# A change to a kernel

A Trainium2 kernel in raw Bass. Each change is traced through the code before it is run; then its result is given, and at the end why.

## The inputs

From the reference program:

~~~python
kernel_name = 'mk_decoder_preln_d1_seqx_r4_a3a8f2'
~~~

The reference program's inputs, by name, type and shape:

~~~text
x: float32 [4, 512, 256]
ctx_1024: float32 [4, 1024, 256]
L0_attn_Wq: float32 [256, 256]
L0_attn_Wk: float32 [256, 256]
L0_attn_Wv: float32 [256, 256]
L0_attn_q_gamma: float32 [16]
L0_attn_q_beta: float32 [16]
L0_attn_k_gamma: float32 [16]
L0_attn_k_beta: float32 [16]
L0_attn_Wo: float32 [256, 256]
L0_attn_bo: float32 [256]
L0_xattn_ln_g: float32 [256]
L0_xattn_ln_b: float32 [256]
L0_xattn_Wq: float32 [256, 1024]
L0_xattn_Wkv: float32 [256, 2048]
L0_xattn_Wm: float32 [256, 1024]
L0_xattn_Wo: float32 [1024, 256]
L0_xattn_bo: float32 [256]
L0_ffn_Wqkv: float32 [768, 256]
L0_ffn_bqkv: float32 [768]
L0_ffn_Wo: float32 [256, 256]
L0_ffn_bo: float32 [256]
L0_ffn_g1: float32 [256]
L0_ffn_be1: float32 [256]
L0_ffn_g2: float32 [256]
L0_ffn_be2: float32 [256]
L0_ffn_Wg: float32 [8, 256]
L0_ffn_W1: float32 [8, 256, 1024]
L0_ffn_b1: float32 [8, 1024]
L0_ffn_W2: float32 [8, 1024, 256]
L0_ffn_b2: float32 [8, 256]
~~~

## The kernel

This version passes the check below. Parts that the changes do not touch are left out, as marked.

~~~python
from contextlib import ExitStack
import numpy as np
import concourse.bass as bass
from concourse import mybir
F32 = mybir.dt.float32
F32R = mybir.dt.float32r
ALU = mybir.AluOpType
ACT = mybir.ActivationFunctionType
AX = mybir.AxisListType.X
ds = bass.ds
P = 128
B, S, D = 4, 512, 256
KT = D // P
TPB = S // P
NT = B * TPB
EPS = 1e-5
HA, DA = 16, 16
QUADS = HA // 4
NQ = B * QUADS
TRI = [0, 128, 384, 768]
TRI_KEYS = [0, 512, 896, 1152]
TRI_LEN = 1280
HB, DB = 16, 64
CTX = 1024
KEYS = S + CTX
TRI_BLOCKS = [[(0, 0), (0, 1), (0, 2), (0, 3)], [(1, 1), (1, 2), (1, 3)], [(2, 2), (2, 3), (3, 3)]]
KC = KEYS // 512
KEY_TILES = KEYS // P
PAIRS = HB // 2
CHUNKS = 27
NPROB = 4
UNITS = 2 * TPB
C_O, C_Y, C_ALL = 22, 29, 40
HC, DC = 4, 64
E, DF = 8, 1024
FT = DF // P
class Chain:
    def __init__(self, eng, sem, base, per, alone=None):
        self.alone = alone
        self.eng, self.sem, self.base, self.per, self.k = eng, sem, base, per, 0
    def link(self, ins):
        self.k += 1
        ins.then_inc(self.sem, 1)
        self.eng.wait_ge(self.sem, self.base + self.k + 1)
        if self.alone is not None:
            self.eng.sem_inc(self.alone, 1)
    def done(self):
        assert self.k == self.per, (self.k, self.per)
def build(nc, io, out, last_stage=3):
    top = ExitStack()
    with top:
        def sb(name, shape, dt=F32, ctx=top):
            return ctx.enter_context(nc.sbuf_tensor(name, shape, dt))
        def sem(name):
            return top.enter_context(nc.semaphore(name))
        ps = top.enter_context(nc.psum_tensor("ps", [P, 8, 512], F32))
        x_sb = sb("x_sb", [P, NT, D])
        ident = sb("ident", [P, P])
# ... lines 59 to 121 left out
        rinv = sb("rinv", [P, UNITS], ctx=ctx_b)
        oT = sb("oT", [P, S], ctx=ctx_b)
        ctx_b.close()
        yT = sb("yT", [P, KT, NT * P])
        y_sb = sb("y_sb", [P, NT, D])
        emask = sb("emask", [P, NT, E])
        g2 = sb("g2", [P, D])
        be2 = sb("be2", [P, D])
        ctx_c = ExitStack()
        wqkv_c = sb("wqkv_c", [P, KT, 3 * D], ctx=ctx_c)
        wo_c = sb("wo_c", [P, KT, D], ctx=ctx_c)
        wg_c = sb("wg_c", [P, KT, E], ctx=ctx_c)
# ... lines 134 to 141 left out
        prod2 = sb("prod2", [P, B, D], ctx=ctx_c)
# ... lines 143 to 148 left out
        yT_c = sb("yT_c", [P, KT, S], ctx=ctx_c)
        lg = sb("lg", [P, B, E], ctx=ctx_c)
        lgm = sb("lgm", [P, B], ctx=ctx_c)
        lge = sb("lge", [P, B, E], ctx=ctx_c)
        lgi = sb("lgi", [P, B], ctx=ctx_c)
        ctx_c.close()
        w1 = sb("w1", [P, 2, KT, DF])
        w2 = sb("w2", [P, 2, FT, D])
        b1 = sb("b1", [P, E, FT])
        b2 = sb("b2", [P, E, D])
        hT = sb("hT", [P, FT, S])
        moe_t = sb("moe_t", [P, 2, D])
        z = sb("z", [P, TPB, D])
        load_x = sem("load_x")
        load_a = sem("load_a")
        load_b = sem("load_b")
        load_c = sem("load_c")
        load_e = sem("load_e")
        stage_end = sem("stage_end")
        alone = sem("alone")
        const_set = sem("const_set")
        counters = []
        def counter(name):
            counters.append(sem(name))
            return counters[-1]
# ... lines 174 to 195 left out
        b_out, b_o, b_y, b_x = counter("b_out"), counter("b_o"), counter("b_y"), counter("b_x")
        c_qk_ps, c_dve, c_exp_in, c_exp = counter("c_qk_ps"), counter("c_dve"), counter("c_exp_in"), counter("c_exp")
        c_otr, c_oT, c_proj, c_var, c_rstd = counter("c_otr"), counter("c_oT"), counter("c_proj"), counter("c_var"), counter("c_rstd")
        c_ytr, c_yT, c_yTg, c_lg = counter("c_ytr"), counter("c_yT"), counter("c_yTg"), counter("c_lg")
        e_w, e_h_ps, e_h, e_o_ps, e_o, e_t = [counter("e_w0"), counter("e_w1")], counter("e_h_ps"), counter("e_h"), counter("e_o_ps"), counter("e_o"), counter("e_t")
        z_dve, z_var, z_rstd, z_out, stored = counter("z_dve"), counter("z_var"), counter("z_rstd"), counter("z_out"), counter("stored")
        block = top.enter_context(nc.Block())
        ENGINES = 5
        def end_stage(eng, n):
            eng.drain().then_inc(stage_end, 1)
            eng.wait_ge(stage_end, ENGINES * n)
        def cast(ap):
            return ap.bitcast(F32)
        def ln_stats(v, s, j, tiles, chained=1):
# ... lines 210 to 216 left out
            c.link(last)
            v.tensor_scalar(ve[:, :], mv[:, :, 1], EPS, None, ALU.add).then_inc(ln_var[s], 1)
            v.wait_ge(ln_rstd[s], j * chained + 2)
            if chained == 2:
                c.link(v.tensor_tensor(ve2[:, :], mv[:, :, 1], rstd[:, :], ALU.mult))
                c.link(v.tensor_tensor(ve2[:, :], ve2[:, :], rstd[:, :], ALU.mult))
                v.tensor_scalar(ve2[:, :], ve2[:, :], EPS, None, ALU.add).then_inc(ln_var[s], 1)
                v.wait_ge(ln_rstd[s], j * chained + 2 + 1)
                c.link(v.tensor_tensor(rstd[:, :], rstd[:, :], rstd2[:, :], ALU.mult))
# ... lines 226 to 233 left out
        def ln_power(g, s, j, chained=1):
            g.wait_ge(ln_var[s], j * chained + 2)
            if chained == 2:
                g.wait_ge(ln_xn[s], j + 1)
            g.tensor_tensor(rstd[:, :], ve[:, :], neg_half[:, 0:TPB], ALU.pow).then_inc(ln_rstd[s], 1)
            if chained == 2:
                g.wait_ge(ln_var[s], j * chained + 2 + 1)
                g.tensor_tensor(rstd2[:, :], ve2[:, :], neg_half[:, 0:TPB], ALU.pow).then_inc(ln_rstd[s], 1)
        def ln_transpose(pe, s, j, bank):
            pe.wait_ge(ln_xn[s], j + 2)
            for k in range(KT):
                for t in range(TPB):
                    last = pe.transpose(ps[:, bank + k, t * P:(t + 1) * P], xn[:, t, k * P:(k + 1) * P], ident[:, :])
                last.then_inc(ln_tr[s], 1)
        def row(ap, n):
            return ap.rearrange("(a n) -> a n", a=1).broadcast_to([P, n])
        @block.sync
        def _(sp):
            sp.dma_start(x_sb[:, :, :], io["x"].rearrange("(t p) d -> p t d", p=P)).then_inc(load_x, 16)
            sp.dma_start(ident[:, :], io["ident"]).then_inc(load_a, 16)
            sp.dma_start(mask[:, :], io["mask"]).then_inc(load_a, 16)
            sp.dma_start(wqkv_a[:, :, :], io["a_wqkv"].rearrange("(k p) n -> p k n", p=P)).then_inc(load_a, 16)
            sp.dma_start(rope_cos[:, :, :], io["cos"].rearrange("(t p) d -> p t d", p=P)).then_inc(load_a, 16)
            sp.dma_start(rope_sin[:, :, :], io["sin"].rearrange("(t p) d -> p t d", p=P)).then_inc(load_a, 16)
            sp.dma_start(gb[:, :, :].rearrange("p a d -> p (a d)"), row(io["gb"], 8 * DA)).then_inc(load_a, 16)
            sp.dma_start(bo_a[:, :], row(io["a_bo"], D)).then_inc(load_a, 16)
            for c in counters:
                sp.sem_inc(c, 1)
            sp.wait_ge(const_set, 1)
            for h in range(4):
                sp.dma_start(wo_a[32 * h:32 * h + DA, :, :],
                             io["a_wo"].rearrange("(g h d) n -> h d g n", h=4, d=DA)[h]).then_inc(load_a, 16)
            end_stage(sp, 1)
            if last_stage >= 2:
                sp.dma_start(lng[:, :], io["ln_g"]).then_inc(load_b, 16)
                sp.dma_start(lnb[:, :], io["ln_b"]).then_inc(load_b, 16)
                sp.dma_start(bo_b[:, :], row(io["b_bo"], D)).then_inc(load_b, 16)
                with sp.Fori(0, B * PAIRS) as i:
                    b = sp.snap(i // PAIRS)
                    hp = sp.snap(i % PAIRS)
                    sp.wait_ge(b_pq, i + 1)
                    for w_s, name in ((wq_s, "b_wq"), (wk_s, "b_wk"), (wm_s, "b_wm")):
                        sp.dma_start(w_s[:, :, :], io[name].rearrange("(k p) (h n) -> h p k n", p=P, n=P)[hp])\
                            .then_inc(b_w, 16)
                    sp.dma_start(memT[:, :, :], io["ctxT"].rearrange("b (k p) n -> b p k n", p=P)[b])\
                        .then_inc(b_w, 16)
                    sp.wait_ge(b_pv_ps, i + 1)
                    sp.dma_start(wv_s[:, :, :], io["b_wv"].rearrange("(k p) (h n) -> h p k n", p=P, n=P)[hp])\
                        .then_inc(b_wv, 16)
                    sp.wait_ge(b_y, i + 1)
                    sp.dma_start(wo_s[:, :], io["b_wo"].rearrange("(h p) n -> h p n", p=P)[hp]).then_inc(b_wo, 16)
            end_stage(sp, 2)
            if last_stage >= 3:
                for dst, src in ((wqkv_c, "c_wqkv"), (wo_c, "c_wo"), (wg_c, "c_wg")):
                    sp.dma_start(dst[:, :, :], io[src].rearrange("(k p) n -> p k n", p=P)).then_inc(load_c, 16)
                for dst, src, n in ((bqkv, "c_bqkv", 3 * D), (bo_c, "c_bo", D), (g1, "c_g1", D), (be1, "c_be1", D),
                                    (g2, "c_g2", D), (be2, "c_be2", D), (rank, "rank", E)):
                    sp.dma_start(dst[:, :], row(io[src], n)).then_inc(load_c, 16)
            end_stage(sp, 3)
            if last_stage >= 3:
                sp.dma_start(b1[:, :, :], io["b1"]).then_inc(load_e, 16)
                sp.dma_start(b2[:, :, :].rearrange("p e d -> p (e d)"), row(io["b2"], E * D)).then_inc(load_e, 16)
                with sp.Fori(0, E // 2) as i:
                    for q in range(2):
                        sp.wait_ge(e_o_ps, i * 32 + 1)
                        sp.dma_start(w1[:, q, :, :], io["w1"].rearrange("(i q) (k p) n -> i q p k n", q=2, p=P)[i, q])\
                            .then_inc(e_w[q], 16)
                        sp.dma_start(w2[:, q, :, :], io["w2"].rearrange("(i q) (f p) n -> i q p f n", q=2, p=P)[i, q])\
                            .then_inc(e_w[q], 16)
            outv = out.rearrange("(j t p) d -> j p t d", t=TPB, p=P)
            with sp.Fori(0, B) as j:
                sp.wait_ge(z_out, j + 2)
                sp.dma_start(outv[j], z[:, :, :]).then_inc(stored, 16)
            sp.wait_ge(stored, 16 * B + 1)
        @block.gpsimd
        def _(g):
# ... lines 310 to 314 left out
            def pool_rows(b, following):
# ... lines 316 to 328 left out
                g.tensor_tensor(x_sb[:, ds(b * TPB, TPB), :], x_sb[:, ds(b * TPB, TPB), :],
                                bo_a[:, :].unsqueeze(1).broadcast_to([P, TPB, D]), ALU.add).then_inc(bias_added[0], 1)
            ln_power(g, 0, 0)
            with g.Fori(0, B - 1) as b:
# ... lines 333 to 338 left out
                def normed(h):
                    g.wait_ge(a_rinv, n * 4 + h + 1 + 1)
                    g.sem_inc(alone, 1)
                    for qt in range(TPB):
                        pr = prob_a[:, h, TRI[qt]:TRI[qt] + (qt + 1) * P]
                        g.tensor_scalar(pr, pr, rinv_a[:, h, qt:qt + 1], 1.0, ALU.mult, ALU.mult)\
                            .then_inc(a_prob, 1)
# ... lines 346 to 368 left out
                            .then_inc(b_prob, 1)
            end_stage(g, 2)
            if last_stage >= 3:
                g.wait_ge(load_c, 160)
                with g.Fori(0, TPB) as p:
                    ln_power(g, 2, p)
                    g.wait_ge(ln_xn[2], p + 2)
                    g.wait_ge(c_var, p + 2)
                    g.tensor_tensor(rstd2[:, :], ve2[:, :], neg_half[:, 0:TPB], ALU.pow).then_inc(c_rstd, 1)
                    g.wait_ge(c_yT, (p + 1) * 2 + 1)
                    for s in range(B):
                        g.tensor_copy(yT[:, :, ds((s * TPB + p) * P, P)], yT_c[:, :, s * P:(s + 1) * P]).then_inc(c_yTg, 1)
            end_stage(g, 3)
            if last_stage >= 3:
                with g.Fori(0, B) as j:
                    g.wait_ge(z_var, j + 2)
                    g.tensor_tensor(rstd2[:, :], ve2[:, :], neg_half[:, 0:TPB], ALU.pow).then_inc(z_rstd, 1)
        @block.scalar
        def _(a):
            a.wait_ge(load_x, 16)
            def xnT_out(b):
                for k in range(KT):
                    a.wait_ge(ln_tr[0], b * KT + k + 1 + 1)
                    a.activation(xnT_a[:, k, :], ps[:, 6 + k, :], ACT.Copy).then_inc(ln_xnT[0], 1)
# ... lines 393 to 406 left out
            def high_parts(n, b, q):
                a.wait_ge(a_tr, n * 4 + 1)
                for c, (st, places) in enumerate(((q_st, (0, 2)), (k_st, (0, 1)))):
                    src = qkr[:, ds(b * TPB, TPB), ds(q * 64 + c * D, 64)].rearrange("p t (h d) -> p t h d", h=4)
                    for e in places:
                        a.activation(st[:, :, :, e * DA:(e + 1) * DA], src, ACT.Copy).then_inc(a_hi, 1)
            def T_out_act(n):
                a.wait_ge(a_tr, n * 4 + 1 + 1)
                a.activation(qT_a[:, 0, :], ps[:, 0, :], ACT.Copy).then_inc(a_T_act, 1)
                a.wait_ge(a_tr, n * 4 + 2 + 1)
                a.activation(kT_a[:, 0, :], ps[:, 1, :], ACT.Copy).then_inc(a_T_act, 1)
# ... lines 418 to 426 left out
            def pta_out(n, h):
                a.wait_ge(a_pt, n * 12 + 3 * h + 1 + 1)
                a.activation(probT_a[:, h, 0:512], ps[:, 6 + (3 + 3 * h) % 2, :], ACT.Copy).then_inc(a_pt_act, 1)
            def oT_out(n):
                a.wait_ge(a_pv, n + 1 + 1)
                a.activation(oT_a[:, :], ps[:, 6, :], ACT.Copy).then_inc(a_o, 1)
# ... lines 433 to 463 left out
                def exp(i, u):
                    a.wait_ge(b_max, i * UNITS + u + 1 + 1)
                    if u >= NPROB:
                        a.wait_ge(b_pt, i * CHUNKS + 3 * (u - NPROB) + 6 + 1)
                    a.activation(prob[:, u % NPROB, :], ps[:, 3 * (u % 2):3 * (u % 2) + 3, :], ACT.Exp,
                                 bias=nmax[:, u:u + 1], accum_out=rsum[:, u:u + 1]).then_inc(b_exp, 1)
                def v_out(i, c):
                    a.wait_ge(b_pt, i * CHUNKS + c + 1 + 1)
                    a.wait_ge(b_out, i + 1)
                    a.activation(v_b[:, 4 * c:4 * c + 4, :], ps[:, 6 + c % 2, :], ACT.Copy).then_inc(b_pt_act, 1)
                def pt_out(i, u):
                    for c in (0, 2):
                        a.wait_ge(b_pt, i * CHUNKS + 3 * (u + 1) + c + 1 + 1)
                        a.activation(probT[:, u // 4, 4 * c:4 * c + 4, (u % 4) * P:(u % 4 + 1) * P],
                                     ps[:, 6 + (3 * (u + 1) + c) % 2, :], ACT.Copy).then_inc(b_pt_act, 1)
# ... lines 479 to 488 left out
                def vf_out(n):
                    a.wait_ge(b_pv_ps, n + 1 + 1)
                    a.activation(kv_f[:, 3, :], ps[:, 5, :], ACT.Copy).then_inc(b_v_f, 1)
# ... lines 492 to 514 left out
            if last_stage >= 3:
                with a.Fori(0, TPB) as p:
# ... lines 517 to 522 left out
                    for k in range(KT):
                        a.wait_ge(c_otr, p * KT + k + 2)
                        a.activation(oT_c[:, k, :], ps[:, 6 + k, :], ACT.Copy).then_inc(c_oT, 1)
                    a.wait_ge(c_yTg, p * 4 + 1)
                    for k in range(KT):
                        a.wait_ge(c_ytr, p * KT + k + 2)
                        a.activation(yT_c[:, k, :], ps[:, 6 + k, :], ACT.Copy).then_inc(c_yT, 1)
            end_stage(a, 3)
            if last_stage >= 3:
                a.wait_ge(load_e, 32)
                with a.Fori(0, E // 2) as i:
                    for q in range(2):
                        with a.Fori(0, B) as c:
                            n = a.snap(i * 8 + q * 4 + c)
                            a.wait_ge(e_o_ps, n * 4 + 1)
                            for f in range(FT):
                                a.wait_ge(e_h_ps, n * FT + f + 2)
                                a.activation(hT[:, f, :], ps[:, f % 4, :], ACT.Relu,
                                             bias=b1[:, ds(i * 2 + q, 1), f]).then_inc(e_h, 1)
        @block.vector
        def _(v):
            v.wait_ge(load_a, 16 * 11)
# ... lines 545 to 551 left out
            full = [P, TPB, 2, DA]
            def table(dst, trig, r):
                return v.tensor_tensor(dst[:, :, :, :], trig[:, :, :].unsqueeze(2).broadcast_to(full),
                                       gb[:, 2 * r:2 * r + 2, :].unsqueeze(1).broadcast_to(full), ALU.mult)
# ... lines 556 to 593 left out
            def low_parts(n, b, q):
                for c2, (st, places) in enumerate(((q_st, (1, 3)), (k_st, (2, 3)))):
                    src = qkr[:, ds(b * TPB, TPB), ds(q * 64 + c2 * D, 64)].rearrange("p t (h d) -> p t h d", h=4)
                    v.wait_ge(a_hi, n * 4 + 2 * c2 + 1 + 1)
                    for e in places:
                        v.tensor_tensor(st[:, :, :, e * DA:(e + 1) * DA], src,
                                        cast(st[:, :, :, 0:DA]), ALU.subtract).then_inc(a_lo, 1)
            def T_out_dve(n):
                v.wait_ge(a_tr, n * 4 + 3 + 1)
                v.tensor_copy(qT_a[:, 1, :], ps[:, 2, :]).then_inc(a_T_dve, 1)
                v.wait_ge(a_tr, n * 4 + 4 + 1)
                v.tensor_copy(kT_a[:, 1, :], ps[:, 3, :]).then_inc(a_T_dve, 1)
            def maxes(n, h):
                v.wait_ge(a_s, n * 4 + h + 1 + 1)
                base = 3 * (h % 2)
                for qt in range(TPB):
                    bank, off = (base, TRI[qt]) if qt < 2 else (base + qt - 1, 0)
                    last = v.tensor_reduce(nmax_a[:, h, qt:qt + 1], ps[:, bank, off:off + (qt + 1) * P],
                                           AX, ALU.max, negate=True)
                last.then_inc(a_max, 1)
            def inverse(n, h):
                v.wait_ge(a_exp, n * 4 + h + 1 + 1)
                v.reciprocal(rinv_a[:, h, :], rsum_a[:, h, :]).then_inc(a_rinv, 1)
            def pta_out_dve(n, h):
                for j in (1, 2):
                    v.wait_ge(a_pt, n * 12 + 3 * h + j + 1 + 1)
                    v.tensor_copy(probT_a[:, h, 512 + 384 * (j - 1):512 + 384 * j],
                                  ps[:, 6 + (3 + 3 * h + j) % 2, 0:384]).then_inc(a_pt_dve, 1)
            def add_out(n, b):
                for half in range(2):
                    v.wait_ge(a_y, 2 * n + half + 1 + 1)
                    xb = x_sb[:, ds(b * TPB + 2 * half, 2), :]
                    v.tensor_tensor(xb, ps[:, 7 - half, :].rearrange("p (t n) -> p t n", n=D), xb, ALU.add)\
                        .then_inc(a_x, 1)
# ... lines 628 to 663 left out
                def rowmax(i, u):
                    v.wait_ge(b_s, i * UNITS + u + 1 + 1)
                    v.tensor_reduce(nmax[:, u:u + 1], ps[:, 3 * (u % 2):3 * (u % 2) + 3, :]
                                    .rearrange("p a n -> p (a n)"), AX, ALU.max, negate=True).then_inc(b_max, 1)
                def inverse_b(i, u):
                    v.wait_ge(b_exp, i * UNITS + u + 1 + 1)
                    v.reciprocal(rinv[:, u:u + 1], rsum[:, u:u + 1]).then_inc(b_rinv, 1)
                def v_out_dve(i):
                    v.wait_ge(b_pt, i * CHUNKS + 2 + 1)
                    v.wait_ge(b_out, i + 1)
                    v.tensor_copy(v_b[:, 4:8, :], ps[:, 7, :].rearrange("p (a n) -> p a n", a=4)).then_inc(b_pt_dve, 1)
                def pt_out_dve(i, u):
                    cc = 3 * (u + 1) + 1
                    v.wait_ge(b_pt, i * CHUNKS + cc + 1 + 1)
                    v.tensor_copy(probT[:, u // 4, 4:8, (u % 4) * P:(u % 4 + 1) * P],
                                  ps[:, 6 + cc % 2, :].rearrange("p (a n) -> p a n", a=4)).then_inc(b_pt_dve, 1)
# ... lines 680 to 721 left out
            if last_stage >= 3:
                v.wait_ge(load_c, 160)
                with v.Fori(0, TPB) as p:
# ... lines 725 to 763 left out
                    c.link(last)
                    v.tensor_scalar(ve2[:, :], mv[:, :, 1], EPS, None, ALU.add).then_inc(c_var, 1)
                    v.wait_ge(c_rstd, p + 2)
                    for t in range(B):
# ... lines 768 to 775 left out
                    c.link(v.tensor_copy(y_sb[:, :, :].rearrange("p (s q) d -> p q s d", s=B)[:, ds(p, 1), :, :]
                                         .rearrange("p a s d -> p (a s) d"), r_c[:, :, :]))
                    v.wait_ge(c_lg, p + 2)
                    c.link(v.tensor_copy(lg[:, :, :], ps[:, 4, 0:B * E].rearrange("p (s e) -> p s e", e=E)))
                    c.link(v.tensor_reduce(lgm[:, :], lg[:, :, :], AX, ALU.max))
# ... lines 781 to 789 left out
                    c.done()
            end_stage(v, 3)
            if last_stage >= 3:
                v.wait_ge(load_e, 32)
                with v.Fori(0, E // 2) as i:
                    for q in range(2):
                        with v.Fori(0, B) as c4:
                            n = v.snap(i * 8 + q * 4 + c4)
                            ex = v.snap(i * 2 + q)
                            for t in range(TPB):
                                v.wait_ge(e_o_ps, n * 4 + t + 2)
                                v.tensor_tensor(moe_t[:, t % 2, :], ps[:, 4 + t, 0:D],
                                                b2[:, ds(ex, 1), :].rearrange("p a d -> p (a d)"), ALU.add)\
                                    .then_inc(e_t, 1)
                                v.wait_ge(e_t, n * 4 + t + 2)
                                yt = y_sb[:, ds(c4 * TPB + t, 1), :].rearrange("p a d -> p (a d)")
                                v.scalar_tensor_tensor(yt, moe_t[:, t % 2, :],
                                                       emask[:, ds(c4 * TPB + t, 1), ds(ex, 1)].rearrange("p a e -> p (a e)"),
                                                       yt, ALU.mult, ALU.add).then_inc(e_o, 1)
                v.wait_ge(e_o, E * NT + 1)
                with v.Fori(0, B) as j:
                    c = Chain(v, z_dve, j * 5, 5, alone)
                    yt = lambda t: y_sb[:, j * TPB + t, :]
                    for t in range(TPB):
                        last = v.bn_stats(stats[:, t, :], yt(t))
                    c.link(last)
                    for t in range(TPB):
                        last = v.bn_aggr(mv[:, t, :], stats[:, t, :])
                    c.link(last)
                    v.tensor_scalar(ve2[:, :], mv[:, :, 1], EPS, None, ALU.add).then_inc(z_var, 1)
                    v.wait_ge(z_rstd, j + 2)
                    v.wait_ge(stored, j * 16 + 1)
# ... lines 822 to 829 left out
                    c.done()
                    v.tensor_tensor(z[:, :, :], z[:, :, :], x_sb[:, ds(j * TPB, TPB), :], ALU.add).then_inc(z_out, 1)
            else:
                with v.Fori(0, B) as j:
                    v.wait_ge(stored, j * 16 + 1)
                    v.tensor_copy(z[:, :, :], x_sb[:, ds(j * TPB, TPB), :]).then_inc(z_out, 1)
        @block.tensor
        def _(pe):
# ... lines 838 to 908 left out
            def out_a(n, q):
                pe.wait_ge(a_o, n + 1 + 1)
                for t in range(TPB):
                    last = pe.matmul(ps[:, 7 - t // 2, (t % 2) * D:(t % 2 + 1) * D], oT_a[:, t * P:(t + 1) * P],
                                     wo_a[:, ds(q, 1), :].rearrange("p a n -> p (a n)"), start=True, stop=True)
                    if t % 2:
                        last.then_inc(a_y, 1)
# ... lines 916 to 943 left out
                def project(bank, w_s, rhs):
                    for k in range(KT):
                        last = pe.matmul(ps[:, bank, :], w_s[:, k, :], rhs(k), start=k == 0, stop=k == KT - 1)
                    return last
                own = lambda n: lambda k: xnT[:, k, ds((n // PAIRS) * S, S)]
                def project_k(n):
                    pe.wait_ge(b_w, n * 64 + 64 + 1)
                    project(0, wk_s, own(n))
                    project(1, wm_s, lambda k: memT[:, k, 0:512])
                    project(2, wm_s, lambda k: memT[:, k, 512:1024]).then_inc(b_pk, 1)
                def project_q(n):
                    project(3, wq_s, own(n)).then_inc(b_pq, 1)
                def project_v(n):
                    pe.wait_ge(b_wv, n * 16 + 16 + 1)
                    project(5, wv_s, own(n)).then_inc(b_pv_ps, 1)
# ... lines 959 to 1030 left out
            if last_stage >= 3:
                pe.wait_ge(load_c, 160)
                with pe.Fori(0, TPB) as p:
# ... lines 1034 to 1046 left out
                    last.then_inc(c_qk_ps, 1)
                    pe.wait_ge(c_dve, p * C_ALL + C_O + 1)
                    for k in range(KT):
                        for t in range(B):
# ... lines 1051 to 1057 left out
                    last.then_inc(c_proj, 1)
                    pe.wait_ge(c_dve, p * C_ALL + C_Y + 1)
                    for k in range(KT):
                        for t in range(B):
                            last = pe.transpose(ps[:, 6 + k, t * P:(t + 1) * P], r_c[:, t, k * P:(k + 1) * P], ident[:, :])
                        last.then_inc(c_ytr, 1)
                    pe.wait_ge(c_yT, p * KT + 2 + 1)
                    for t in range(B):
                        for k in range(KT):
                            last = pe.matmul(ps[:, 4, t * E:(t + 1) * E], yT_c[:, k, t * P:(t + 1) * P], wg_c[:, k, :],
                                             start=k == 0, stop=k == KT - 1)
                    last.then_inc(c_lg, 1)
            end_stage(pe, 3)
            if last_stage >= 3:
                with pe.Fori(0, E // 2) as i:
                    for q in range(2):
                        pe.wait_ge(e_w[q], i * 32 + 32 + 1)
                        pe.sem_inc(alone, 1)
                        with pe.Fori(0, B) as c:
                            n = pe.snap(i * 8 + q * 4 + c)
                            for f in range(FT):
                                if f >= 4:
                                    pe.wait_ge(e_h, n * FT + f - 3 + 1)
                                for k in range(KT):
                                    last = pe.matmul(ps[:, f % 4, :], w1[:, q, k, f * P:(f + 1) * P],
                                                     yT[:, k, ds(c * S, S)], start=k == 0, stop=k == KT - 1)
                                last.then_inc(e_h_ps, 1)
                            pe.wait_ge(e_h, n * FT + FT + 1)
                            for t in range(TPB):
                                pe.wait_ge(e_t, n * 4 + 1)
                                for f in range(FT):
                                    last = pe.matmul(ps[:, 4 + t, 0:D], hT[:, f, t * P:(t + 1) * P], w2[:, q, f, :],
                                                     start=f == 0, stop=f == FT - 1)
                                last.then_inc(e_o_ps, 1)
def layout(inputs):
    a = {k: np.ascontiguousarray(np.asarray(v)) for k, v in inputs.items()}
    pos = np.arange(S, dtype=np.float32)[:, None]
    di = np.arange(0, DA, 2, dtype=np.float32) / np.float32(DA)
    theta = pos * np.exp(-di * np.float32(np.log(10000.0))).astype(np.float32)
    cos = np.repeat(np.cos(theta), 2, axis=1).astype(np.float32)
    sin = np.repeat(np.sin(theta), 2, axis=1).astype(np.float32)
    sign = np.concatenate([-np.ones(DA // 2), np.ones(DA // 2)]).astype(np.float32)
    turn = lambda w: np.concatenate([w[1::2], w[::2]])
    qg, qb, kg, kb = (a["L0_attn_" + n] for n in ("q_gamma", "q_beta", "k_gamma", "k_beta"))
    inner = HB * DB
    return {
        "x": a["x"].reshape(B * S, D),
        "ident": np.eye(P, dtype=np.float32),
        "mask": np.triu(np.full((P, P), -1e30, np.float32), 1),
        "cos": cos, "sin": sin * sign,
        "gb": np.concatenate([qg, kg, turn(qg), turn(kg), qb, kb, turn(qb), turn(kb)]),
        "a_wqkv": np.concatenate([a["L0_attn_Wq"].T, a["L0_attn_Wk"].T, a["L0_attn_Wv"].T], axis=1),
        "a_wo": a["L0_attn_Wo"].T, "a_bo": a["L0_attn_bo"],
        "ctxT": a["ctx_1024"].transpose(0, 2, 1),
        "ln_g": a["L0_xattn_ln_g"].reshape(KT, P).T, "ln_b": a["L0_xattn_ln_b"].reshape(KT, P).T, "b_bo": a["L0_xattn_bo"],
        "b_wq": a["L0_xattn_Wq"], "b_wk": a["L0_xattn_Wkv"][:, :inner], "b_wv": a["L0_xattn_Wkv"][:, inner:],
        "b_wm": a["L0_xattn_Wm"], "b_wo": a["L0_xattn_Wo"],
        "c_wqkv": a["L0_ffn_Wqkv"].T, "c_wo": a["L0_ffn_Wo"].T, "c_wg": a["L0_ffn_Wg"].T,
        "c_bqkv": a["L0_ffn_bqkv"], "c_bo": a["L0_ffn_bo"],
        "c_g1": a["L0_ffn_g1"], "c_be1": a["L0_ffn_be1"], "c_g2": a["L0_ffn_g2"], "c_be2": a["L0_ffn_be2"],
        "rank": np.arange(E, dtype=np.float32),
        "w1": a["L0_ffn_W1"], "b1": a["L0_ffn_b1"].reshape(E, FT, P).transpose(2, 0, 1), "w2": a["L0_ffn_W2"], "b2": a["L0_ffn_b2"].reshape(E * D),
    }
def kernel(**inputs):
    import concourse.bacc as _bacc
    from concourse.bass_utils import run_bass_kernel_spmd as _run
    nc = _bacc.Bacc("TRN2", target_bir_lowering=False, num_devices=1)
    arrays, io = {}, {}
    for name, v in layout(inputs).items():
        v = np.ascontiguousarray(v)
        arrays["in_" + name] = v
        io[name] = nc.dram_tensor("in_" + name, v.shape, mybir.dt.from_np(v.dtype), kind="ExternalInput").ap()
    out = nc.dram_tensor("out_0", (B * S, D), F32, kind="ExternalOutput").ap()
    build(nc, io, out)
    r = _run(nc, [arrays], core_ids=[0])
    return r.results[0]["out_0"].reshape(B, S, D)
~~~

## The check

Each version is built for the chip and then run in the instruction-level simulator with its race detector on. The run must end, and the outputs must be finite and agree with the reference within bounds. A version can fail by a data race, a semaphore race, a deadlock, NaN or inf, wrong values, a read of memory that it has not written, or a refusal by the build. The simulator fills memory that was never written with NaN and refuses most reads of bytes that still belong to an earlier tile.

## Change 1, to the kernel above

~~~diff
--- before.py
+++ after.py
@@ -34,6 +34,10 @@
 HC, DC = 4, 64
 E, DF = 8, 1024
 FT = DF // P
+MT = (B * S + E * (P - 1)) // P
+STEPS = MT - 1
+assert MT % 2 == 1
+X_W1, X_W2, X_B1, X_B2, X_ALL = 0, KT * DF, KT * DF + FT * D, KT * DF + FT * D + FT, KT * DF + FT * D + FT + D
 class Chain:
     def __init__(self, eng, sem, base, per, alone=None):
         self.alone = alone
@@ -122,11 +126,15 @@
         rinv = sb("rinv", [P, UNITS], ctx=ctx_b)
         oT = sb("oT", [P, S], ctx=ctx_b)
         ctx_b.close()
-        yT = sb("yT", [P, KT, NT * P])
         y_sb = sb("y_sb", [P, NT, D])
         emask = sb("emask", [P, NT, E])
         g2 = sb("g2", [P, D])
         be2 = sb("be2", [P, D])
+        zeros = sb("zeros", [P, D])
+        before = sb("before", [P, P])
+        ones = sb("ones", [P, P])
+        route_c = sb("route_c", [P, NT + E * E + MT])
+        lane = sb("lane", [P, 1])
         ctx_c = ExitStack()
         wqkv_c = sb("wqkv_c", [P, KT, 3 * D], ctx=ctx_c)
         wo_c = sb("wo_c", [P, KT, D], ctx=ctx_c)
@@ -152,12 +160,29 @@
         lge = sb("lge", [P, B, E], ctx=ctx_c)
         lgi = sb("lgi", [P, B], ctx=ctx_c)
         ctx_c.close()
-        w1 = sb("w1", [P, 2, KT, DF])
-        w2 = sb("w2", [P, 2, FT, D])
-        b1 = sb("b1", [P, E, FT])
-        b2 = sb("b2", [P, E, D])
-        hT = sb("hT", [P, FT, S])
-        moe_t = sb("moe_t", [P, 2, D])
+        wx = sb("wx", [P, 2, X_ALL])
+        b_w1 = lambda q: wx[:, q, X_W1:X_W2].rearrange("p (k n) -> p k n", n=DF)
+        b_w2 = lambda q: wx[:, q, X_W2:X_B1].rearrange("p (f n) -> p f n", n=D)
+        r_over = sb("r_over", [P, E, NT])
+        r_cnt = sb("r_cnt", [P, E])
+        r_tiles = sb("r_tiles", [P, E])
+        r_low = sb("r_low", [P, E, E])
+        r_start = sb("r_start", [P, E])
+        r_end = sb("r_end", [P, E])
+        r_slot = sb("r_slot", [P, NT, E])
+        r_posf = sb("r_posf", [P, NT])
+        r_past = sb("r_past", [P, MT, E - 1])
+        r_exp = sb("r_exp", [P, MT])
+        r_pos = sb("r_pos", [P, NT], mybir.dt.int32)
+        r_row = sb("r_row", [P, MT], mybir.dt.int32)
+        row_q = sb("row_q", [P, 2], mybir.dt.int32)
+        ys = sb("ys", [P, 2, D])
+        ysT = sb("ysT", [P, 2, KT, P])
+        hT = sb("hT", [P, 2, FT, P])
+        eo = sb("eo", [P, 2, D])
+        moe = sb("moe", [P, NT, D])
+        sorted_y = nc.dram_tensor("sorted_y", (MT * P, D), F32, kind="Internal").ap()
+        sorted_o = nc.dram_tensor("sorted_o", (MT * P, D), F32, kind="Internal").ap()
         z = sb("z", [P, TPB, D])
         load_x = sem("load_x")
         load_a = sem("load_a")
@@ -196,8 +221,16 @@
         b_out, b_o, b_y, b_x = counter("b_out"), counter("b_o"), counter("b_y"), counter("b_x")
         c_qk_ps, c_dve, c_exp_in, c_exp = counter("c_qk_ps"), counter("c_dve"), counter("c_exp_in"), counter("c_exp")
         c_otr, c_oT, c_proj, c_var, c_rstd = counter("c_otr"), counter("c_oT"), counter("c_proj"), counter("c_var"), counter("c_rstd")
-        c_ytr, c_yT, c_yTg, c_lg = counter("c_ytr"), counter("c_yT"), counter("c_yTg"), counter("c_lg")
-        e_w, e_h_ps, e_h, e_o_ps, e_o, e_t = [counter("e_w0"), counter("e_w1")], counter("e_h_ps"), counter("e_h"), counter("e_o_ps"), counter("e_o"), counter("e_t")
+        c_ytr, c_yT, c_lg = counter("c_ytr"), counter("c_yT"), counter("c_lg")
+        r_ps, r_dve, r_rows, r_slots = counter("r_ps"), counter("r_dve"), counter("r_rows"), counter("r_slots")
+        zeroed, zero_set = counter("zeroed"), counter("zero_set")
+        row_set = counter("row_set")
+        e_scat, e_back = sem("e_scat"), sem("e_back")
+        e_w = [sem("e_w0"), sem("e_w1")]
+        e_y = [counter("e_y0"), counter("e_y1")]
+        e_st = [counter("e_st0"), counter("e_st1")]
+        e_tr, e_yT, e_h_ps, e_h = counter("e_tr"), counter("e_yT"), counter("e_h_ps"), counter("e_h")
+        e_o_ps, e_o = counter("e_o_ps"), counter("e_o")
         z_dve, z_var, z_rstd, z_out, stored = counter("z_dve"), counter("z_var"), counter("z_rstd"), counter("z_out"), counter("stored")
         block = top.enter_context(nc.Block())
         ENGINES = 5
@@ -284,22 +317,40 @@
                     sp.dma_start(wo_s[:, :], io["b_wo"].rearrange("(h p) n -> h p n", p=P)[hp]).then_inc(b_wo, 16)
             end_stage(sp, 2)
             if last_stage >= 3:
+                sp.wait_ge(zero_set, 1 + 1)
+                sp.dma_start(sorted_y.rearrange("(j p) d -> p j d", p=P),
+                             zeros[:, :].unsqueeze(1).broadcast_to([P, MT, D])).then_inc(zeroed, 16)
                 for dst, src in ((wqkv_c, "c_wqkv"), (wo_c, "c_wo"), (wg_c, "c_wg")):
                     sp.dma_start(dst[:, :, :], io[src].rearrange("(k p) n -> p k n", p=P)).then_inc(load_c, 16)
                 for dst, src, n in ((bqkv, "c_bqkv", 3 * D), (bo_c, "c_bo", D), (g1, "c_g1", D), (be1, "c_be1", D),
                                     (g2, "c_g2", D), (be2, "c_be2", D), (rank, "rank", E)):
                     sp.dma_start(dst[:, :], row(io[src], n)).then_inc(load_c, 16)
+                sp.dma_start(route_c[:, :], row(io["route"], NT + E * E + MT)).then_inc(load_e, 16)
+                for dst, src in ((lane, "lane"), (before, "before"), (ones, "ones")):
+                    sp.dma_start(dst[:, :], io[src]).then_inc(load_e, 16)
             end_stage(sp, 3)
             if last_stage >= 3:
-                sp.dma_start(b1[:, :, :], io["b1"]).then_inc(load_e, 16)
-                sp.dma_start(b2[:, :, :].rearrange("p e d -> p (e d)"), row(io["b2"], E * D)).then_inc(load_e, 16)
-                with sp.Fori(0, E // 2) as i:
+                ysv = sorted_y.rearrange("(j p) d -> j p d", p=P)
+                eov = sorted_o.rearrange("(j p) d -> j p d", p=P)
+                def load_tile(n, q):
+                    sp.dma_start(ys[:, q, :], ysv[n]).then_inc(e_y[q], 16)
+                def sp_step(i, q, ahead):
+                    n = i * 2 + q
+                    if ahead:
+                        sp.wait_ge(e_tr, n + 1 + 1)
+                        load_tile(n + 2, q)
+                    sp.wait_ge(e_o, n + 1 + 1)
+                    sp.dma_start(eov[n], eo[:, q, :]).then_inc(e_st[q], 16)
+                sp.wait_ge(e_scat, 16 * NT)
+                load_tile(0, 0)
+                load_tile(1, 1)
+                with sp.Fori(0, MT // 2 - 1) as i:
                     for q in range(2):
-                        sp.wait_ge(e_o_ps, i * 32 + 1)
-                        sp.dma_start(w1[:, q, :, :], io["w1"].rearrange("(i q) (k p) n -> i q p k n", q=2, p=P)[i, q])\
-                            .then_inc(e_w[q], 16)
-                        sp.dma_start(w2[:, q, :, :], io["w2"].rearrange("(i q) (f p) n -> i q p f n", q=2, p=P)[i, q])\
-                            .then_inc(e_w[q], 16)
+                        sp_step(i, q, True)
+                i = MT // 2 - 1
+                sp_step(i, 0, True)
+                sp_step(i, 1, False)
+                sp_step(i + 1, 0, False)
             outv = out.rearrange("(j t p) d -> j p t d", t=TPB, p=P)
             with sp.Fori(0, B) as j:
                 sp.wait_ge(z_out, j + 2)
@@ -369,20 +420,51 @@
                             .then_inc(b_prob, 1)
             end_stage(g, 2)
             if last_stage >= 3:
+                g.memset(zeros[:, :], 0.0).then_inc(zero_set, 1)
                 g.wait_ge(load_c, 160)
                 with g.Fori(0, TPB) as p:
                     ln_power(g, 2, p)
                     g.wait_ge(ln_xn[2], p + 2)
                     g.wait_ge(c_var, p + 2)
                     g.tensor_tensor(rstd2[:, :], ve2[:, :], neg_half[:, 0:TPB], ALU.pow).then_inc(c_rstd, 1)
-                    g.wait_ge(c_yT, (p + 1) * 2 + 1)
-                    for s in range(B):
-                        g.tensor_copy(yT[:, :, ds((s * TPB + p) * P, P)], yT_c[:, :, s * P:(s + 1) * P]).then_inc(c_yTg, 1)
             end_stage(g, 3)
             if last_stage >= 3:
-                with g.Fori(0, B) as j:
-                    g.wait_ge(z_var, j + 2)
+                def load_expert(n, q):
+                    g.tensor_copy(row_q[:, q:q + 1], r_row[:, ds(n, 1)]).then_inc(row_set, 1)
+                    g.wait_ge(row_set, n + 1 + 1)
+                    g.sem_inc(alone, 1)
+                    g.indirect_dma_start(wx[:, q, :], None, io["experts"],
+                                         bass.IndirectOffsetOnAxis(ap=row_q[:, q:q + 1], axis=0)).then_inc(e_w[q], 16)
+                def rows_back(j):
+                    for t in range(TPB):
+                        n = j * TPB + t
+                        g.indirect_dma_start(moe[:, n, :], None, sorted_o,
+                                             bass.IndirectOffsetOnAxis(ap=r_pos[:, n:n + 1], axis=0)).then_inc(e_back, 16)
+                def z_power(j):
+                    g.wait_ge(z_var, j + 1 + 1)
                     g.tensor_tensor(rstd2[:, :], ve2[:, :], neg_half[:, 0:TPB], ALU.pow).then_inc(z_rstd, 1)
+                g.wait_ge(r_rows, 1 + 1)
+                load_expert(0, 0)
+                g.wait_ge(r_slots, 1 + 1)
+                g.wait_ge(zeroed, 16 + 1)
+                for t in range(NT):
+                    g.indirect_dma_start(sorted_y, bass.IndirectOffsetOnAxis(ap=r_pos[:, t:t + 1], axis=0),
+                                         y_sb[:, t, :], None).then_inc(e_scat, 16)
+                load_expert(1, 1)
+                with g.Fori(0, MT // 2 - 1) as i:
+                    for q in range(2):
+                        g.wait_ge(e_o, i * 2 + q + 1 + 1)
+                        load_expert(i * 2 + q + 2, q)
+                g.wait_ge(e_o, MT - 2 + 1)
+                load_expert(MT - 1, 0)
+                g.wait_ge(e_st[0], 16 * (MT // 2 + 1) + 1)
+                g.wait_ge(e_st[1], 16 * (MT // 2) + 1)
+                rows_back(0)
+                for j in range(B - 1):
+                    g.wait_ge(e_back, (j + 1) * 16 * TPB)
+                    rows_back(j + 1)
+                    z_power(j)
+                z_power(B - 1)
         @block.scalar
         def _(a):
             a.wait_ge(load_x, 16)
@@ -523,22 +605,28 @@
                     for k in range(KT):
                         a.wait_ge(c_otr, p * KT + k + 2)
                         a.activation(oT_c[:, k, :], ps[:, 6 + k, :], ACT.Copy).then_inc(c_oT, 1)
-                    a.wait_ge(c_yTg, p * 4 + 1)
+                    a.wait_ge(c_lg, p + 1)
                     for k in range(KT):
                         a.wait_ge(c_ytr, p * KT + k + 2)
                         a.activation(yT_c[:, k, :], ps[:, 6 + k, :], ACT.Copy).then_inc(c_yT, 1)
             end_stage(a, 3)
             if last_stage >= 3:
-                a.wait_ge(load_e, 32)
-                with a.Fori(0, E // 2) as i:
+                def act_tile(i, q, used=True):
+                    n = i * 2 + q
+                    a.wait_ge(e_w[q], i * 16 + 16)
+                    if used:
+                        a.wait_ge(e_o_ps, n - 1 + 1)
+                    for half in range(2):
+                        a.wait_ge(e_h_ps, n * 2 + half + 1 + 1)
+                        for f in range(4 * half, 4 * half + 4):
+                            a.activation(hT[:, q, f, :], ps[:, 2 * q + half, (f % 4) * P:(f % 4 + 1) * P], ACT.Relu,
+                                         bias=wx[:, q, X_B1 + f:X_B1 + f + 1]).then_inc(e_h, 1)
+                act_tile(0, 0, False)
+                act_tile(0, 1, False)
+                with a.Fori(1, MT // 2) as i:
                     for q in range(2):
-                        with a.Fori(0, B) as c:
-                            n = a.snap(i * 8 + q * 4 + c)
-                            a.wait_ge(e_o_ps, n * 4 + 1)
-                            for f in range(FT):
-                                a.wait_ge(e_h_ps, n * FT + f + 2)
-                                a.activation(hT[:, f, :], ps[:, f % 4, :], ACT.Relu,
-                                             bias=b1[:, ds(i * 2 + q, 1), f]).then_inc(e_h, 1)
+                        act_tile(i, q)
+                act_tile(MT // 2, 0)
         @block.vector
         def _(v):
             v.wait_ge(load_a, 16 * 11)
@@ -790,26 +878,58 @@
                     c.done()
             end_stage(v, 3)
             if last_stage >= 3:
-                v.wait_ge(load_e, 32)
-                with v.Fori(0, E // 2) as i:
+                v.wait_ge(load_e, 16 * 4)
+                v.wait_ge(r_ps, 1 + 1)
+                v.wait_ge(c_dve, TPB * C_ALL + 1)
+                c = Chain(v, r_dve, 0, 13)
+                step128 = route_c[:, 0:NT].unsqueeze(1).broadcast_to([P, E, NT])
+                lower = route_c[:, NT:NT + E * E].rearrange("p (a b) -> p a b", b=E)
+                c.link(v.tensor_copy(r_cnt[:, :], ps[:, 1, 0:E]))
+                c.link(v.tensor_tensor(r_over[:, :, :], r_cnt[:, :].unsqueeze(2).broadcast_to([P, E, NT]), step128, ALU.is_gt))
+                c.link(v.tensor_reduce(r_tiles[:, :], r_over[:, :, :], AX, ALU.add))
+                c.link(v.tensor_tensor(r_low[:, :, :], r_tiles[:, :].unsqueeze(1).broadcast_to([P, E, E]), lower, ALU.mult))
+                c.link(v.tensor_reduce(r_start[:, :], r_low[:, :, :], AX, ALU.add))
+                c.link(v.tensor_tensor(r_end[:, :], r_start[:, :], r_tiles[:, :], ALU.add))
+                c.link(v.tensor_tensor(r_past[:, :, :], r_end[:, 0:E - 1].unsqueeze(1).broadcast_to([P, MT, E - 1]),
+                                       route_c[:, NT + E * E:].unsqueeze(2).broadcast_to([P, MT, E - 1]), ALU.is_le))
+                c.link(v.tensor_reduce(r_exp[:, :], r_past[:, :, :], AX, ALU.add))
+                c.link(v.tensor_scalar(r_exp[:, :], r_exp[:, :], float(P), None, ALU.mult))
+                v.tensor_tensor(r_row[:, :], r_exp[:, :], lane[:, 0:1].broadcast_to([P, MT]), ALU.add).then_inc(r_rows, 1)
+                c.link(v.tensor_scalar(r_start[:, :], r_start[:, :], float(P), None, ALU.mult))
+                c.link(v.tensor_tensor(r_slot[:, :, :], ps[:, 0, 0:NT * E].rearrange("p (t e) -> p t e", e=E),
+                                       r_start[:, :].unsqueeze(1).broadcast_to([P, NT, E]), ALU.add))
+                c.link(v.tensor_tensor(r_slot[:, :, :], r_slot[:, :, :], emask[:, :, :], ALU.mult))
+                c.link(v.tensor_reduce(r_posf[:, :], r_slot[:, :, :], AX, ALU.add))
+                c.done()
+                v.tensor_copy(r_pos[:, :], r_posf[:, :]).then_inc(r_slots, 1)
+                def rows_T(n, q):
+                    v.wait_ge(e_tr, n + 1 + 1)
+                    v.tensor_copy(ysT[:, q, :, :], ps[:, 4 + q, 0:KT * P].rearrange("p (k n) -> p k n", k=KT))\
+                        .then_inc(e_yT, 1)
+                def dve_step(i, q, ahead):
+                    n = i * 2 + q
+                    if ahead:
+                        rows_T(n + 2, q)
+                    v.wait_ge(e_o_ps, n + 1 + 1)
+                    v.wait_ge(e_w[q], i * 16 + 16)
+                    v.wait_ge(e_st[q], i * 16 + 1)
+                    v.tensor_tensor(eo[:, q, :], ps[:, 6 + q, 0:D], wx[:, q, X_B2:X_ALL], ALU.add).then_inc(e_o, 1)
+                rows_T(0, 0)
+                rows_T(1, 1)
+                with v.Fori(0, MT // 2 - 1) as i:
                     for q in range(2):
-                        with v.Fori(0, B) as c4:
-                            n = v.snap(i * 8 + q * 4 + c4)
-                            ex = v.snap(i * 2 + q)
-                            for t in range(TPB):
-                                v.wait_ge(e_o_ps, n * 4 + t + 2)
-                                v.tensor_tensor(moe_t[:, t % 2, :], ps[:, 4 + t, 0:D],
-                                                b2[:, ds(ex, 1), :].rearrange("p a d -> p (a d)"), ALU.add)\
-                                    .then_inc(e_t, 1)
-                                v.wait_ge(e_t, n * 4 + t + 2)
-                                yt = y_sb[:, ds(c4 * TPB + t, 1), :].rearrange("p a d -> p (a d)")
-                                v.scalar_tensor_tensor(yt, moe_t[:, t % 2, :],
-                                                       emask[:, ds(c4 * TPB + t, 1), ds(ex, 1)].rearrange("p a e -> p (a e)"),
-                                                       yt, ALU.mult, ALU.add).then_inc(e_o, 1)
-                v.wait_ge(e_o, E * NT + 1)
+                        dve_step(i, q, True)
+                i = MT // 2 - 1
+                dve_step(i, 0, True)
+                dve_step(i, 1, False)
+                dve_step(i + 1, 0, False)
                 with v.Fori(0, B) as j:
-                    c = Chain(v, z_dve, j * 5, 5, alone)
+                    c = Chain(v, z_dve, j * 6, 6, alone)
                     yt = lambda t: y_sb[:, j * TPB + t, :]
+                    v.wait_ge(e_back, (j + 1) * 16 * TPB)
+                    v.wait_ge(e_scat, 16 * NT)
+                    c.link(v.tensor_tensor(y_sb[:, ds(j * TPB, TPB), :], y_sb[:, ds(j * TPB, TPB), :],
+                                           moe[:, ds(j * TPB, TPB), :], ALU.add))
                     for t in range(TPB):
                         last = v.bn_stats(stats[:, t, :], yt(t))
                     c.link(last)
@@ -1069,26 +1189,61 @@
                     last.then_inc(c_lg, 1)
             end_stage(pe, 3)
             if last_stage >= 3:
-                with pe.Fori(0, E // 2) as i:
-                    for q in range(2):
-                        pe.wait_ge(e_w[q], i * 32 + 32 + 1)
-                        pe.sem_inc(alone, 1)
-                        with pe.Fori(0, B) as c:
-                            n = pe.snap(i * 8 + q * 4 + c)
-                            for f in range(FT):
-                                if f >= 4:
-                                    pe.wait_ge(e_h, n * FT + f - 3 + 1)
-                                for k in range(KT):
-                                    last = pe.matmul(ps[:, f % 4, :], w1[:, q, k, f * P:(f + 1) * P],
-                                                     yT[:, k, ds(c * S, S)], start=k == 0, stop=k == KT - 1)
-                                last.then_inc(e_h_ps, 1)
-                            pe.wait_ge(e_h, n * FT + FT + 1)
-                            for t in range(TPB):
-                                pe.wait_ge(e_t, n * 4 + 1)
-                                for f in range(FT):
-                                    last = pe.matmul(ps[:, 4 + t, 0:D], hT[:, f, t * P:(t + 1) * P], w2[:, q, f, :],
-                                                     start=f == 0, stop=f == FT - 1)
-                                last.then_inc(e_o_ps, 1)
+                pe.wait_ge(load_e, 16 * 4)
+                pe.wait_ge(c_dve, TPB * C_ALL + 1)
+                pe.matmul(ps[:, 0, 0:NT * E], before[:, :], emask[:, :, :].rearrange("p t e -> p (t e)"),
+                          start=True, stop=False)
+                for t in range(1, NT):
+                    pe.matmul(ps[:, 0, t * E:NT * E], ones[:, :], emask[:, 0:NT - t, :].rearrange("p t e -> p (t e)"),
+                              start=False, stop=t == NT - 1)
+                for t in range(NT):
+                    last = pe.matmul(ps[:, 1, 0:E], ones[:, :], emask[:, t, :], start=t == 0, stop=t == NT - 1)
+                last.then_inc(r_ps, 1)
+                def transpose_rows(i, q):
+                    pe.wait_ge(e_y[q], i * 16 + 16 + 1)
+                    for k in range(KT):
+                        last = pe.transpose(ps[:, 4 + q, k * P:(k + 1) * P], ys[:, q, k * P:(k + 1) * P], ident[:, :])
+                    last.then_inc(e_tr, 1)
+                def first_layer(i, q):
+                    pe.wait_ge(e_w[q], i * 16 + 16)
+                    pe.wait_ge(e_yT, i * 2 + q + 1 + 1)
+                    for f in range(FT):
+                        for k in range(KT):
+                            last = pe.matmul(ps[:, 2 * q + f // 4, (f % 4) * P:(f % 4 + 1) * P],
+                                             b_w1(q)[:, k, f * P:(f + 1) * P], ysT[:, q, k, :],
+                                             start=k == 0, stop=k == KT - 1)
+                        if f % 4 == 3:
+                            last.then_inc(e_h_ps, 1)
+                def second_layer(i, q, used=True):
+                    n = i * 2 + q
+                    pe.wait_ge(e_h, n * FT + FT + 1)
+                    if used:
+                        pe.wait_ge(e_o, n - 1 + 1)
+                    for f in range(FT):
+                        last = pe.matmul(ps[:, 6 + q, 0:D], hT[:, q, f, :], b_w2(q)[:, f, :],
+                                         start=f == 0, stop=f == FT - 1)
+                    last.then_inc(e_o_ps, 1)
+                pe.wait_ge(r_slots, 1 + 1)
+                transpose_rows(0, 0)
+                transpose_rows(0, 1)
+                def two_tiles(i, used=True):
+                    first_layer(i, 1)
+                    transpose_rows(i + 1, 0)
+                    second_layer(i, 0, used)
+                    first_layer(i + 1, 0)
+                    transpose_rows(i + 1, 1)
+                    second_layer(i, 1, used)
+                first_layer(0, 0)
+                two_tiles(0, False)
+                with pe.Fori(1, MT // 2 - 1) as i:
+                    two_tiles(i)
+                i = MT // 2 - 1
+                first_layer(i, 1)
+                transpose_rows(i + 1, 0)
+                second_layer(i, 0)
+                first_layer(i + 1, 0)
+                second_layer(i, 1)
+                second_layer(i + 1, 0)
 def layout(inputs):
     a = {k: np.ascontiguousarray(np.asarray(v)) for k, v in inputs.items()}
     pos = np.arange(S, dtype=np.float32)[:, None]
@@ -1116,7 +1271,13 @@
         "c_bqkv": a["L0_ffn_bqkv"], "c_bo": a["L0_ffn_bo"],
         "c_g1": a["L0_ffn_g1"], "c_be1": a["L0_ffn_be1"], "c_g2": a["L0_ffn_g2"], "c_be2": a["L0_ffn_be2"],
         "rank": np.arange(E, dtype=np.float32),
-        "w1": a["L0_ffn_W1"], "b1": a["L0_ffn_b1"].reshape(E, FT, P).transpose(2, 0, 1), "w2": a["L0_ffn_W2"], "b2": a["L0_ffn_b2"].reshape(E * D),
+        "route": np.concatenate([np.arange(NT) * P, np.tril(np.ones((E, E)), -1).ravel(), np.arange(MT)]).astype(np.float32),
+        "lane": np.arange(P, dtype=np.float32)[:, None],
+        "before": np.triu(np.ones((P, P), np.float32), 1), "ones": np.ones((P, P), np.float32),
+        "experts": np.concatenate([a["L0_ffn_W1"].reshape(E, KT, P, DF).transpose(0, 2, 1, 3).reshape(E * P, KT * DF),
+                                   a["L0_ffn_W2"].reshape(E, FT, P, D).transpose(0, 2, 1, 3).reshape(E * P, FT * D),
+                                   a["L0_ffn_b1"].reshape(E, FT, P).transpose(0, 2, 1).reshape(E * P, FT),
+                                   np.repeat(a["L0_ffn_b2"], P, axis=0)], axis=1),
     }
 def kernel(**inputs):
     import concourse.bacc as _bacc
~~~

### Trace

1. The diff in order.
- Constants: MT=(2048+8·127)//128 = 3064//128 = 23, odd; X_W1=0, X_W2=2048, X_B1=4096, X_B2=4104, X_ALL=4360.
- Buffers: `yT`, `w1`, `w2`, `b1`, `b2`, `moe_t` go; `zeros`, `before`, `ones`, `route_c`, `lane`, `wx`, the `r_*` set, `row_q`, `ys`, `ysT`, a smaller `hT`, `eo`, `moe` and DRAM `sorted_y`, `sorted_o` come.
- Semaphores: `c_yTg`, `e_t` go; `r_*`, `zeroed`, `zero_set`, `row_set`, `e_y`, `e_st`, `e_tr`, `e_yT` are counters (base 1); `e_scat`, `e_back`, `e_w` are plain (base 0).
- sync: zero fill, constants, row tiles in, expert results out.
- gpsimd: memset, scatter, expert gathers, result gathers, `z_power`.
- scalar: `c_lg` replaces `c_yTg`; `act_tile`.
- vector: routing chain of 13, `rows_T`, `dve_step`, final chain of 6.
- tensor: counts in banks 0 and 1, hidden in 0–3, transposes in 4–5, outputs in 6–7.
- layout: `route`, `lane`, `before`, `ones`, `experts`.

2. Space. Stage E formerly held yT 16384, w1 16384, w2 16384, b1 256, b2 8192, hT 16384, moe_t 2048 bytes. Now wx takes 34880, moe 16384, hT 8192, ys+ysT+eo 6144, and about 6 KiB of small tables. Both this and the stage C footprint shrink.

3. Stage C: who protects `yT_c` now that gpsimd no longer reads it? The remaining reader is the gate matmul, which ends in `last.then_inc(c_lg, 1)`. `a.wait_ge(c_lg, p + 1)` needs p finished passes above base 1: p=0 passes, p=3 needs three. `r_c` and `y_sb` are unaffected.
`zeros` is written after end_stage 2, and sync waits `zero_set` 2 before the fill. Gpsimd's memset precedes its `load_c` wait, so no circle arises. The 23-fold repeat is in the source only; destinations are distinct.

4. Counting matmuls. `before` is strictly upper, so out[m] counts earlier lanes with the same expert. For t=1..15 `ones` adds emask[0:16-t] to columns from 8t: block T receives tiles T-1..0. The first matmul writes all 128 columns with start=True, so later start=False writes find set bits and add, the rule the Trainium skill states for PSUM. Does stop on only the last eight columns matter? The skill says `last_mm` has no observable effect on hardware. Bank 1 is a separate group of 16. Every sum is an exact small integer.

5. Routing chain. Links: cnt, over, tiles, low, start, end, past, exp, exp·128, start·128, slot, mult, posf = 13, matching `Chain(v, r_dve, 0, 13)`. Tiles = number of 128t below cnt = ceil(cnt/128). Their sum cannot exceed 23. `r_past` is end ≤ m over seven experts, so the expert is 0..7 even for unused tiles; r_row ≤ 7·128+127 = 1023, within 1024 rows. `r_start` is scaled only after `r_end` has used it. r_pos ends under 2944 and is unique per token. `emask` must be one-hot; its producing lines (781–789) are left out. The old code multiplies expert output by it with no other gate, and `rank` beside `lgm` fits a one-hot, but that is not printed.
DVE reads constants after `load_e` 64 (four DMAs) and PSUM after `r_ps`; each has one PSUM input at most.

6. Do banks 0 and 1 get overwritten by hidden matmuls while DVE reads the counts? `pe.wait_ge(r_slots, 1 + 1)` precedes `first_layer(0, 0)`, and `r_slots` follows the linked reads.

7. Scatter. gpsimd loads expert 0 after `r_rows`, waits `r_slots` and `zeroed` 17, then issues 16 scatters, all adding to `e_scat`. Only the total 256 is awaited, by sync before `load_tile(0, 0)` and by vector before rewriting `y_sb`; a partial count cannot satisfy it. The scatters land on disjoint rows, so they need no mutual order. Rows never scattered hold zeros.

8. Tiles in. sync n=0: `e_tr` ≥2 (tile 0 transposed), load tile 2 into ys[0]. Loop i=0..9 loads 2..21; `sp_step(10, 0, True)` loads 22. PE waits e_y[q] i·16+17: 17, 33, ... for 12 and 11 loads. A reload is issued only after PE consumed the former load, so no two are in flight on one e_y.

9. Transposes. `transpose_rows(i+1,0)` overwrites bank 4 after `first_layer(i,0)` waited e_yT for tile 2i, i.e. after DVE's copy. `transpose_rows(i+1,1)` follows `first_layer(i,1)` likewise. Can `rows_T(n+2,q)` overwrite ysT[q] under a running first layer? It waits e_tr for the later transpose, issued behind that first layer, and the skill states that matmuls complete in program order.

10. Hidden banks. Tile n uses 2q and 2q+1. ACT reads half 0 after e_h_ps 2n+2 while PE is in the other bank. `first_layer(i+1,0)` comes after `second_layer(i,0)`, which waits e_h 8n+9, hence after all ACT reads; q=1 has the same shape in the next call. Within a bank each f finishes k=0,1 before the next start, so clearing bits loses no sum. hT[q] is reused after e_o_ps ≥ n, which is tile n-2 done. Bank 6+q is reused after e_o ≥ n, which is DVE done with n-2.

11. Weights. Gather n+2 waits e_o of tile n: i=0,q=0 waits 2; i=9,q=1 waits 21 and loads 21; then `MT - 2 + 1`=22 means tiles 0..20, and 22 loads into slot 0. e_o follows the b2 read, which follows PE's second layer, which follows ACT's bias reads. All three waiters pass e_w before the next gather can add to it. `row_q` is rewritten only after that chain; `row_set` waits 2, 3, ..., 24 match its order. The row is 4360 floats on both sides, and the concatenated parts are 2048, 2048, 8, 256.

12. Does anything circle? Tile 0: second layer needs e_h 9; DVE does rows_T(2) first, whose load needs only e_tr 2; PE transposes tile 2 before second_layer(0,0). Then e_o 0 releases gather 2, which first_layer(1,0) needs. sync stores 0, then loads 3 after e_tr 3, before transpose_rows(1,1). DVE's rows_T(3) waits on that, and second_layer(0,1) needs only ACT. Middle trips repeat this. Last: PE `two_tiles(9)` reaches first_layer(10,0) and tile 21's transpose; the tail does tile 22 with no further transposes, matching DVE's three tail steps and ACT's `act_tile(11, 0)`.

13. Results. eo[q] is rewritten after e_st[q] ≥ 16i+1. Final waits 16·12+1 and 16·11+1 match 12 and 11 stores, so all of `sorted_o` is written before gathering. rows_back(j+1) starts only after e_back is 64(j+1), so the vector wait cannot be filled by later gathers. z_power(j) needs z_var j+2, which vector reaches after e_back 64(j+1): no cycle. The final chain gains exactly one link, 5 to 6, base j·6. It adds moe to y_sb as the old accumulation did.

14. Layout and legality: indices are int32 [P,1]; indirect DMAs are on gpsimd; biases are [P,1]; gpsimd touches no PSUM. W1 rows (k,p) go to row e·128+p, column k·1024+n, as `b_w1` reads.

15. Weighing: no ordering gap or wrong number appears. The riskiest access is the gather into wx[q], closed by `g.wait_ge(e_o, i * 2 + q + 1 + 1)`. Remaining doubt lies in the unseen emask lines and in the builder's handling of the indirect transfers. The forecast is a pass.

Verdict before the run: it passes the check (chance of passing: 77 in 100).

### Result

The version passed the check.

## Why change 1 passed

A near version failed with a data race:

~~~text
RaceCondition: Single-core race (core 0)
WRITE(prod2) without proper synchronization with prior op WRITE(before) that updates load_e to 48, but this WRITE only waited on load_e >= 0. The prior op is SDMA packets on HWDGE queue of SP (qSPDynamicHW) engines 0,1,2,3,4,5,6,7,8,9,10,11,12,13,14,15 (#220 on engine 0).
Prior Instruction I-235 :  SP DMACopy out=[dt.float32@before_set:[[128, 128], [1, 128]]] in=[dt.float32@in_before_set:[[128, 128], [1, 128]]] queue=qSPDynamicHW mode=Copy oob_is_err=True cce_op=AluOpType.bypass single_packet=False ant_dge_precooked=True  update:S[load_e]+=16
[cut]
~~~

From that version to this one (the hunks that bear on the fault; 8 others are left out):

~~~diff
--- before.py
+++ after.py
@@ -131,4 +131,9 @@
         g2 = sb("g2", [P, D])
         be2 = sb("be2", [P, D])
+        zeros = sb("zeros", [P, D])
+        before = sb("before", [P, P])
+        ones = sb("ones", [P, P])
+        route_c = sb("route_c", [P, NT + E * E + MT])
+        lane = sb("lane", [P, 1])
         ctx_c = ExitStack()
         wqkv_c = sb("wqkv_c", [P, KT, 3 * D], ctx=ctx_c)
@@ -159,9 +164,4 @@
         b_w1 = lambda q: wx[:, q, X_W1:X_W2].rearrange("p (k n) -> p k n", n=DF)
         b_w2 = lambda q: wx[:, q, X_W2:X_B1].rearrange("p (f n) -> p f n", n=D)
-        zeros = sb("zeros", [P, D])
-        before = sb("before", [P, P])
-        ones = sb("ones", [P, P])
-        route_c = sb("route_c", [P, NT + E * E + MT])
-        lane = sb("lane", [P, 1])
         r_over = sb("r_over", [P, E, NT])
         r_cnt = sb("r_cnt", [P, E])
~~~

It could most easily have broken in where the new routing constants live. Sync starts their loads after `end_stage(sp, 2)`, while pass C still uses its scratch. Here `zeros`, `before`, `ones`, `route_c` and `lane` are allocated ahead of `ctx_c = ExitStack()`, so they stay allocated beside `prod2` and the other `ctx=ctx_c` tensors and cannot share their bytes.

The near version allocated the five after `ctx_c.close()`, where those bytes are handed out again. Its message names the pair: WRITE(`prod2`) against WRITE(`before`). `before` is the third `load_e` transfer (`route_c` 16, `lane` 32, `before` 48), and the other write had waited only on `load_e >= 0`. The printed `load_e` waits, on vector and tensor, come after `end_stage`, too late for writes in pass C.

The rule follows from the code's allocation order and the message: a buffer that reuses a scope's bytes after the scope closes must not be written while that scope's work on the same bytes can still run. The early `zeros` write is safe against pass B scratch because `g.memset` follows `end_stage(g, 2)`.

The two versions also differ in the bases of `e_scat`, `e_back` and `e_w` and in a `g.sem_inc(alone, 1)`. The message does not concern these; each alone is not run.

On a chip. No chip run of this version is shown, and a pass in the simulator leaves that open.

The trace in hindsight. Steps 5 and 7 to 13 carried the forecast, with counts that recompute correctly: 16 scatters to 256, 12 and 11 stores, `row_set` up to 24, the 13-link chain.

Step 2 is false in "about 6 KiB of small tables": the `r_*` tables with `row_q` are 2372 bytes and the five constants 2464, 4836 in all. Its conclusion of a shrink stands.

Step 12 is false in "no further transposes": after `two_tiles(9)` the printed tail still calls `transpose_rows(i + 1, 0)` with i = 10, which transposes tile 22 and feeds the `rows_T` of `dve_step(i, 0, True)`. Its conclusion that nothing circles stands.

The gap is in steps 2 and 3: neither asked whether the early-loaded constants share bytes with `ctx_c` tensors, the fault the near version shows.

Step 5 rested on left-out lines for a one-hot `emask`. The pass settles that doubt and the builder's acceptance of the indirect transfers, for this check only.

To carry over. When a change adds buffers that are loaded before a stage ends, check that they are allocated before that stage's scratch scope opens, not after it closes, or that the load waits for the stage.
